# Router matmul with packed hi/lo weights, and reordered TensorE and GpSimd work in the pipelined adaLN block

A Trainium2 kernel in raw Bass, reviewed for correctness before it was run.

## The reference

~~~python
import numpy as np
import jax
import jax.numpy as jnp
def _softmax(x, axis=-1):
    return jax.nn.softmax(x, axis=axis)
def _gelu(x):
    return jax.nn.gelu(x, approximate=True)
def _silu(x):
    return jax.nn.silu(x)
def _sigmoid(x):
    return jax.nn.sigmoid(x)
def _layernorm(x, axis=-1, eps=1e-05):
    m = jnp.mean(x, axis=axis, keepdims=True)
    v = jnp.var(x, axis=axis, keepdims=True)
    return (x - m) / jnp.sqrt(v + eps)
def _scatter_add(tgt, idx, src, axis=0):
    return tgt.at[idx].add(src)
def _segment_sum(src, seg, n):
    return jax.ops.segment_sum(src, seg, n)
kernel_name = 'mk_adaln_d1_jaxref_r8_1b7f66'
def setup_inputs(seed: int=0):
    np.random.seed(seed)
    _w = jnp.asarray
    def _L0_attn_setup():
        import jax, jax.numpy as jnp
        import numpy as np
        B, T, C = (2, 256, 128)
        DIM, H = (128, 16)
        HD = DIM // H
        key = jax.random.key(seed)
        ks = jax.random.split(key, 6)
        s_in = 1.0 / np.sqrt(C)
        s_proj = 1.0 / np.sqrt(DIM)
        return {'x': jax.random.normal(ks[0], (B, T, C), dtype=jnp.float32), 'Wqkv': jax.random.normal(ks[1], (C, 3 * DIM), dtype=jnp.float32) * s_in, 'bqkv': jnp.zeros((3 * DIM,), dtype=jnp.float32), 'r_sigma': jnp.float32(0.1), 'Wproj': jax.random.normal(ks[2], (DIM, C), dtype=jnp.float32) * s_proj, 'bproj': jnp.zeros((C,), dtype=jnp.float32)}
    _L0_attn_in = _L0_attn_setup()
    def _L0_ffn_setup():
        import jax, jax.numpy as jnp
        import numpy as np
        B, T, D_IN, D_OUT = (4, 256, 128, 128)
        N_EXPERTS, N_ACTIVE = (8, 2)
        key = jax.random.key(seed)
        k1, k2, k3, k4, k5 = jax.random.split(key, 5)
        s_in = 1.0 / np.sqrt(D_IN)
        x = jax.random.normal(k1, (B, T, D_IN), dtype=jnp.float32)
        w_router = jax.random.uniform(k2, (N_EXPERTS, D_IN), jnp.float32, -s_in, s_in)
        b_router = jax.random.uniform(k3, (N_EXPERTS,), jnp.float32, -s_in, s_in)
        w_experts = jax.random.uniform(k4, (N_EXPERTS, D_OUT, D_IN), jnp.float32, -s_in, s_in)
        b_experts = jax.random.uniform(k5, (N_EXPERTS, D_OUT), jnp.float32, -s_in, s_in)
        return {'x': x, 'w_router': w_router, 'b_router': b_router, 'w_experts': w_experts, 'b_experts': b_experts}
    _L0_ffn_in = _L0_ffn_setup()
    _L0_c = _w((lambda *s: np.random.randn(*s).astype(np.float32) * 0.05)(16, 128))
    _L0_wmod = _w((lambda *s: np.random.randn(*s).astype(np.float32) * 0.05)(128, 6 * 128) * 128 ** (-0.5))
    _d = {'L0_attn_x': _L0_attn_in['x'], 'L0_attn_Wqkv': _L0_attn_in['Wqkv'], 'L0_attn_bqkv': _L0_attn_in['bqkv'], 'L0_attn_r_sigma': _L0_attn_in['r_sigma'], 'L0_attn_Wproj': _L0_attn_in['Wproj'], 'L0_attn_bproj': _L0_attn_in['bproj'], 'L0_ffn_w_router': _L0_ffn_in['w_router'], 'L0_ffn_b_router': _L0_ffn_in['b_router'], 'L0_ffn_w_experts': _L0_ffn_in['w_experts'], 'L0_ffn_b_experts': _L0_ffn_in['b_experts'], 'L0_c': _L0_c, 'L0_wmod': _L0_wmod}
    _x0 = _d['L0_attn_x']
    _d['L0_attn_x'] = jax.random.normal(jax.random.fold_in(jax.random.key(seed), 1), (16, 256, 128), dtype=_x0.dtype)
    del _x0
    return _d
def reference(L0_attn_x, L0_attn_Wqkv, L0_attn_bqkv, L0_attn_r_sigma, L0_attn_Wproj, L0_attn_bproj, L0_ffn_w_router, L0_ffn_b_router, L0_ffn_w_experts, L0_ffn_b_experts, L0_c, L0_wmod):
    def _L0_attn_ref(x, Wqkv, bqkv, r_sigma, Wproj, bproj):
        import jax, jax.numpy as jnp
        import numpy as np
        B, T, C = (2, 256, 128)
        DIM, H = (128, 16)
        HD = DIM // H
        b, t, c = x.shape
        qkv = x @ Wqkv + bqkv
        qkv = qkv.reshape(b, t, 3, H, HD).transpose(2, 0, 3, 1, 4)
        q, k, v = (qkv[0], qkv[1], qkv[2])
        qn = jnp.sum(q * q, axis=-1)
        kn = jnp.sum(k * k, axis=-1)
        dot = jnp.einsum('bhid,bhjd->bhij', k, q)
        dist2 = kn[..., :, None] + qn[..., None, :] - 2.0 * dot
        Kmat = jnp.exp(-dist2 * r_sigma)
        out = jnp.einsum('bhij,bhjd->bhid', Kmat, v)
        out = out.transpose(0, 2, 1, 3).reshape(b, t, DIM)
        return out @ Wproj + bproj
    def _L0_ffn_ref(x, w_router, b_router, w_experts, b_experts):
        import jax, jax.numpy as jnp
        import numpy as np
        B, T, D_IN, D_OUT = (4, 256, 128, 128)
        N_EXPERTS, N_ACTIVE = (8, 2)
        gamma = jax.nn.softmax(jnp.einsum('btd,ed->bte', x, w_router) + b_router, axis=-1)
        _, expert_ids = jax.lax.top_k(gamma, N_ACTIVE)
        mask = (expert_ids[..., None] == jnp.arange(N_EXPERTS)).any(axis=-2)
        y_all = jnp.einsum('btd,eod->bteo', x, w_experts) + b_experts
        y = jnp.einsum('bte,bteo->bto', mask.astype(x.dtype), y_all)
        return y
    x = L0_attn_x
    mod = (_silu(L0_c) @ L0_wmod).reshape(L0_c.shape[0], 6, 1, -1)
    sa, ca, ga, sb, cb, gb = (mod[:, 0], mod[:, 1], mod[:, 2], mod[:, 3], mod[:, 4], mod[:, 5])
    ga = (2 * (ga >= 0) - 1) * jnp.maximum(jnp.abs(ga), 0.25)
    gb = (2 * (gb >= 0) - 1) * jnp.maximum(jnp.abs(gb), 0.25)
    h = _layernorm(x, axis=-1) * (1 + ca) + sa
    x = x + ga * _L0_attn_ref(h, L0_attn_Wqkv, L0_attn_bqkv, L0_attn_r_sigma, L0_attn_Wproj, L0_attn_bproj)
    h = _layernorm(x, axis=-1) * (1 + cb) + sb
    x = x + gb * _L0_ffn_ref(h, L0_ffn_w_router, L0_ffn_b_router, L0_ffn_w_experts, L0_ffn_b_experts)
    return x
_drawn_inputs = setup_inputs
def setup_inputs(seed=0):
    import zlib
    import numpy as np
    out = dict(_drawn_inputs(seed))
    spreads = {'L0_attn_bqkv': (0.0, 0.1), 'L0_attn_bproj': (0.0, 0.614)}
    factors = {'L0_ffn_b_experts': 8.0}
    for name, (base, spread) in spreads.items():
        noise = np.random.default_rng([zlib.crc32(name.encode()), seed]).standard_normal(out[name].shape)
        drawn = base * np.exp(spread * noise) if base else spread * noise
        out[name] = jnp.asarray(drawn.astype(out[name].dtype))
    for name, factor in factors.items():
        out[name] = (out[name] * factor).astype(out[name].dtype)
    return out
~~~

## The kernel before

This version passed the check below.

Parts that the change does not touch are left out, as marked.

~~~python
from contextlib import ExitStack
import concourse.bass as bass
from concourse import mybir
F32 = mybir.dt.float32
F32R = mybir.dt.float32r
U32 = mybir.dt.uint32
ALU = mybir.AluOpType
ACT = mybir.ActivationFunctionType
AX = mybir.AxisListType
LN_EPS = 1e-5
GATE_MIN = 0.25
WARM = 20
LOOK = 5
def adaln_block(nc, x, w_qkv, b_qkv, sigma, w_proj, b_proj, w_router, b_router, w_experts, b_experts, cond, w_mod, out):
    NB, T, C = x.shape
    P = 128
    NT = T // P
    NE = w_router.shape[0]
    HD = 8
    H = C // HD
    R = 4
    G = H // R
    ROWS = P // R
    VBLK = 160
    NC = 4
    EC = NE // NC
    RB = 3 * C + NE
    U = 4
    STEPS = NE * NT
    NP = 4
    NQKV = 3 * C
    NW = NE * C + NE
    xv = x.rearrange("b (p t) c -> b p (t c)", t=NT)
    ov = out.rearrange("b (p t) c -> b p (t c)", t=NT)
    cb_dram = nc.dram_tensor("cb_rows", [NB, NQKV], F32).ap()
    rb_dram = nc.dram_tensor("rb_rows", [NB, RB], F32).ap()
    fb_dram = nc.dram_tensor("fb_rows", [NB, NE * C], F32).ap()
    with ExitStack() as ctx:
        def sb(name, shape, dt=F32):
            return ctx.enter_context(nc.sbuf_tensor(name, shape, dt))
        def sem(name):
            return ctx.enter_context(nc.semaphore(name))
        scores = ctx.enter_context(nc.psum_tensor("scores", [P, R, NT * T], F32))
        att_ps = ctx.enter_context(nc.psum_tensor("att_ps", [P, 512], F32))
        work = [ctx.enter_context(nc.psum_tensor(f"work{i}", [P, 512], F32)) for i in range(3)]
        x_all = sb("x_all", [P, NB, NT * C])
        cb_all = sb("cb_all", [P, NB, NQKV])
        rb_all = sb("rb_all", [P, NB, RB])
        fb_all = sb("fb_all", [2 * NE, NB, C], F32R)
        ident = sb("ident", [P, P])
        ident_r = sb("ident_r", [P, P], F32R)
        wq_hi = sb("wq_hi", [P, NQKV], F32R)
        wq_lo = sb("wq_lo", [P, NQKV], F32R)
        we_hi = sb("we_hi", [P, NW], F32R)
        we_lo = sb("we_lo", [P, NW], F32R)
        wproj_sb = sb("wproj_sb", [P, C])
        scale_col = sb("scale_col", [P, 2, NB])
        sig = sb("sig", [P, 3])
        expo = sb("expo", [P, NT])
        eps = sb("eps", [P, NT])
        slot_e = sb("slot_e", [P, NT, 2, NE])
        stats = sb("stats", [P, 2, NT, 6])
        mv = sb("mv", [P, 2, NT, 2])
        ve = sb("ve", [P, 2, NT])
        rstd = sb("rstd", [P, 2, NT])
        xn = sb("xn", [P, 2, NT * C])
        h1_hi = sb("h1_hi", [P, T], F32R)
        h1_lo = sb("h1_lo", [P, T], F32R)
        qk = sb("qk", [P, 2, NT, C])
        sq = sb("sq", [P, 2, NT, C])
# ... lines 71 to 185 left out
        att_ok = sem("att_ok")
        wg_h = sem("wg_h")
        wg_ok = sem("wg_ok")
        xp_ok = sem("xp_ok")
        proj_ps = sem("proj_ps")
        x1_ok = sem("x1_ok")
        ln2_bn = sem("ln2_bn")
        ln2_mv = sem("ln2_mv")
        ln2_ve = sem("ln2_ve")
        ln2_rstd = sem("ln2_rstd")
        x2n_ok = sem("x2n_ok")
        h2_ps = sem("h2_ps")
        h2_hi_ok = sem("h2_hi_ok")
        h2_ok = sem("h2_ok")
        r_ps = sem("r_ps")
        logit_ok = sem("logit_ok")
        top_ok = sem("top_ok")
        topi_ok = sem("topi_ok")
        eq_ok = sem("eq_ok")
        mask_ok = sem("mask_ok")
        m_ps = sem("m_ps")
        m_sb = sem("m_sb")
        fbb_ok = sem("fbb_ok")
        b_ps = sem("b_ps")
        acc_init = sem("acc_init")
        f_ps = sem("f_ps")
        acc_step = sem("acc_step")
        gated_ok = sem("gated_ok")
        res_ok = sem("res_ok")
        stk_q = stk[:, 0:NT * H * ROWS].rearrange("p (h w) -> p h w", w=ROWS)
        stk_k = stk[:, NT * H * ROWS:2 * NT * H * ROWS].rearrange("p (h w) -> p h w", w=ROWS)
        stk_qk = stk[:, :].rearrange("p (a n) -> p a n", a=2)
        NQ = 3 * HD
# ... lines 219 to 241 left out
        def _(sp):
            sp.dma_start(c_sb[:, 0, :], cond).then_inc(ld_c, 16)
            sp.dma_start(w_mod_sb[:, :], w_mod).then_inc(ld_mod, 16)
            sp.dma_start(x_all[:, 0:2, :], xv[0:2].rearrange("b p n -> p b n")).then_inc(ld_x0, 16)
            sp.dma_start(sig[:, 0:1], sigma.partition_broadcast(P)).then_inc(ld_sig, 16)
            sp.dma_start(we_sb[:, :, :], w_experts.rearrange("e o d -> o e d")).then_inc(ld_we, 16)
            sp.dma_start(wr_sb[:, :], w_router).then_inc(ld_wr, 16)
            sp.dma_start(be16[:, 0:NE * C], b_experts.rearrange("e o -> (e o)").partition_broadcast(NB)).then_inc(ld_be, 16)
            sp.dma_start(be16[:, NE * C:NW], b_router.partition_broadcast(NB)).then_inc(ld_br, 16)
            sp.wait_ge(cb_sb, 1)
            sp.dma_start(cb_dram, cb16[:, :]).then_inc(st_cb, 16)
# ... lines 253 to 262 left out
            sp.wait_ge(st_rb, 16)
            sp.dma_start(rb_all[:, 0:LOOK, :], rb_dram[0:LOOK].partition_broadcast(P)).then_inc(rows_in, 16)
            sp.dma_start(cb_all[:, 2:LOOK, :], cb_dram[2:LOOK].partition_broadcast(P)).then_inc(rows_in, 16)
            def store(b):
                sp.wait_ge(res_ok, b + 1)
                sp.dma_start(ov[b], x_all[:, b, :]).then_inc(stored, 16)
            with sp.Fori(0, NB - LOOK, 1) as b:
                sp.wait_ge(rows_in, 48 * b + 48)
                n = b + LOOK
                sp.dma_start(x_all[:, n, :], xv[n]).then_inc(rows_in, 16)
                sp.dma_start(cb_all[:, n, :], cb_dram[n].partition_broadcast(P)).then_inc(rows_in, 16)
                sp.dma_start(rb_all[:, n, :], rb_dram[n].partition_broadcast(P)).then_inc(rows_in, 16)
                store(b)
            with sp.Fori(NB - LOOK, NB, 1) as b:
# ... lines 277 to 279 left out
        def _(pool):
            nc.gpsimd.memset(ident[:, :], 0.0).then_inc(ident_z, 1)
            nc.gpsimd.memset(lo_rows[:, :], 0.0).then_inc(ident_z, 1)
            pool.wait_ge(ident_z, 2)
            nc.gpsimd.affine_select(out=ident[:, :], in_=ident[:, :], compare_op=ALU.not_equal, fill=1.0, base=0,
                                    pattern=[[-1, P]], channel_multiplier=1).then_inc(ident_ok, 1)
            nc.gpsimd.affine_select(out=lo_rows[:, :], in_=lo_rows[:, :], compare_op=ALU.is_ge, fill=-1.0, base=NE - 1,
                                    pattern=[[0, 1]], channel_multiplier=-1).then_inc(const_ok, 1)
            nc.gpsimd.memset(expo[:, :], -0.5).then_inc(expo_ok, 1)
            nc.gpsimd.memset(eps[:, :], LN_EPS).then_inc(expo_ok, 1)
            nc.gpsimd.memset(stk[:, :].bitcast(F32), 0.0).then_inc(const_ok, 1)
            nc.gpsimd.memset(vpad[:, :, :, :, :].rearrange("p a t r n -> p (a t r n)"), 0.0).then_inc(const_ok, 1)
            nc.gpsimd.iota(slot_e[:, :, :, :], [[0, NT], [0, 2], [1, NE]], base=0, channel_multiplier=0,
                           allow_small_or_imprecise_dtypes=True).then_inc(const_ok, 1)
            pool.wait_ge(const_ok, 4)
            nc.gpsimd.memset(stk_q[:, :, NQ + 2:NQ + 4].bitcast(F32), 1.0).then_inc(const_ok, 1)
            nc.gpsimd.memset(stk_k[:, :, NQ:NQ + 2].bitcast(F32), 1.0).then_inc(const_ok, 1)
            def rsqrt(n, b, bn, ve_ok, done):
                wait_apart(pool, bn, b + 1)
                nc.gpsimd.tensor_tensor(ve[:, n, :], mv[:, n, :, 1], eps[:, :], ALU.add).then_inc(ve_ok, 1)
                wait_apart(pool, ve_ok, b + 1)
                nc.gpsimd.tensor_tensor(rstd[:, n, :], ve[:, n, :], expo[:, :], ALU.pow).then_inc(done, 1)
            def step(k, par):
                odd = (par + 1) % 2
                if has(k + 2):
                    rsqrt(0, k + 2, ln1_mv, ln1_ve, ln1_rstd)
                if has(k - 3):
                    b = k - 3
                    wait_apart(pool, acc_step, STEPS * (b + 1))
                    for t in range(NT):
                        i = nc.gpsimd.tensor_tensor(gated[:, t * C:(t + 1) * C], acc[:, odd, t, :], rb_all[:, b, 2 * C:3 * C], ALU.mult)
                    i.then_inc(gated_ok, 1)
                    wait_apart(pool, gated_ok, b + 1)
                    nc.gpsimd.tensor_tensor(x_all[:, b, :], x_all[:, b, :], gated[:, :], ALU.add).then_inc(res_ok, 1)
                if has(k - 2):
                    b = k - 2
                    if has(k - 3):
                        wait_apart(pool, b_ps, b)
                    else:
                        pool.wait_ge(fb_ok, 1)
                    nc.gpsimd.tensor_copy(fb_b[:, :], fb_all[:, b, :].bitcast(F32)).then_inc(fbb_ok, 1)
                if has(k - 1):
                    b = k - 1
                    if has(k - 2):
                        wait_apart(pool, wg_ok, b)
                    else:
                        pool.wait_ge(rows_in, 48)
                        pool.wait_ge(ld_proj, 16 * R)
                    nc.gpsimd.tensor_tensor(wg[:, :], wproj_sb[:, :], rb_all[:, b, 0:C], ALU.mult)
                    nc.gpsimd.tensor_tensor(wg_hi[:, odd, :], wproj_sb[:, :], rb_all[:, b, 0:C], ALU.mult).then_inc(wg_h, 1)
                    wait_apart(pool, wg_h, b + 1)
                    nc.gpsimd.tensor_tensor(wg_lo[:, odd, :], wg[:, :], wg_hi[:, odd, :].bitcast(F32), ALU.subtract).then_inc(wg_ok, 1)
                    for t in range(NT):
                        xs = x_all[:, b, t * C:(t + 1) * C]
                        i = nc.gpsimd.tensor_tensor(xs, xs, rb_all[:, b, C:2 * C], ALU.add)
                    i.then_inc(xp_ok, 1)
                if has(k + 1):
                    b = k + 1
                    pool.wait_ge(qk_sb, NT * (b + 1))
                    flat = qk[:, :, :, :].rearrange("p a t c -> p (a t c)")
                    nc.gpsimd.tensor_tensor(sq[:, :, :, :].rearrange("p a t c -> p (a t c)"), flat, flat, ALU.mult).then_inc(sq_ok, 1)
                if has(k - 1):
                    rsqrt(1, k - 1, ln2_mv, ln2_ve, ln2_rstd)
            steps(pool, step)
        @block.scalar
        def _(act):
            act.dma_start(wqkv_sb[:, :], w_qkv).then_inc(ld_qkv, 16)
            act.dma_start(bq16[:, :], b_qkv.partition_broadcast(NB)).then_inc(ld_bq, 16)
            act.dma_start(bp16[:, :], b_proj.partition_broadcast(NB)).then_inc(ld_bp, 16)
            for r in range(R):
                act.dma_start(wproj_sb[r * ROWS:(r + 1) * ROWS, :],
                              w_proj.rearrange("(g r d) n -> r g d n", g=G, r=R)[r]).then_inc(ld_proj, 16)
            act.dma_start(x_all[:, 2:LOOK, :], xv[2:LOOK].rearrange("b p n -> p b n")).then_inc(rows_in, 16)
            act.wait_ge(ld_c, 16)
            nc.scalar.activation(c_sb[:, 1, :], c_sb[:, 0, :], ACT.Exp, scale=-1.0).then_inc(c_exp, 1)
            act.wait_ge(ld_qkv, 16)
            nc.scalar.copy(wq_hi[:, :], wqkv_sb[:, :]).then_inc(wq_hi_ok, 1)
            def expert_weights():
                act.wait_ge(wet_ps, 1)
                nc.scalar.copy(we_t[:, 0:2 * 512], scores[:, 0:2, :].rearrange("p r n -> p (r n)"))
                nc.scalar.copy(we_t[:, NE * C:NW], scores[:, 2, 0:NE]).then_inc(wet_sb, 1)
                act.wait_ge(wet_sb, 1)
                nc.scalar.copy(we_hi[:, :], we_t[:, :]).then_inc(we_hi_ok, 1)
            def exp(k, g, half):
                n = 4 * k + g
                done = (exp_a, exp_b)[half]
                act.wait_ge((qk_a, qk_b)[half], n + 1)
                if not isinstance(n, int) or n >= NP:
                    act.wait_ge(pv_done, n - NP + 1)
                nc.scalar.activation(probs[:, g, 2 * half:2 * half + 2, :], scores[:, 2 * half:2 * half + 2, :], ACT.Exp).then_inc(done, 1)
            def stack_out(b, q, g, bank):
                act.wait_ge(st_ps, 4 * b + g + 1)
                nc.scalar.copy(st_t[:, q, g, :], work[bank][:, :]).then_inc(st_sb, 1)
            def step(k, par):
                odd = (par + 1) % 2
                a, b, c = range(3)
                if has(k):
                    exp(k, 0, 0)
# ... lines 378 to 380 left out
                if has(k - 1):
                    act.wait_ge(pv_done, 4 * k)
                    nc.scalar.copy(o_hi[:, :], att_ps[:, 0:T]).then_inc(att_hi, 1)
                if has(k - 2):
                    act.wait_ge(h2_ps, k - 1)
                    nc.scalar.activation(h2_hi[:, par, :], work[b][:, 0:T], ACT.Identity, scale=col(scale_col[:, 1, :], k - 2)).then_inc(h2_hi_ok, 1)
                if has(k + 1):
                    act.wait_ge(t1_ps, k + 2)
                    nc.scalar.activation(h1_hi[:, :], work[c][:, 0:T], ACT.Identity, scale=col(scale_col[:, 0, :], k + 1)).then_inc(t1_hi, 1)
                if has(k):
                    exp(k, 1, 0)
# ... lines 392 to 394 left out
                if has(k - 2):
                    act.wait_ge(m_ps, k - 1)
                    nc.scalar.copy(mask_t[:, :], work[a][0:2 * NE, T:2 * T]).then_inc(m_sb, 1)
                if has(k):
                    exp(k, 2, 1)
                if has(k + 1):
# ... lines 401 to 403 left out
                    elif isinstance(k, int) and k == -1:
                        act.wait_ge(sig_ok, 2)
                        act.wait_ge(const_ok, 6)
                    act.wait_ge(qk_sb, NT * (n + 1))
                    nc.scalar.copy(hi_rows_k, twice(1)).then_inc(part_k, 1)
                if has(k - 2):
                    act.wait_ge(b_ps, k - 1)
                    nc.scalar.copy(acc[:, par, :, :].rearrange("p t c -> p (t c)"), work[a][:, 0:NT * C]).then_inc(acc_init, 1)
                if has(k + 1):
                    nc.scalar.activation(hi_rows_q, twice(0), ACT.Identity, scale=sig[:, 1:2]).then_inc(part_q, 1)
# ... lines 414 to 423 left out
        def _(dve):
            v = nc.vector
            dve.wait_ge(c_exp, 1)
            v.tensor_scalar(c_sb[:, 1, :], c_sb[:, 1, :], 1.0, None, ALU.add).then_inc(c_den, 1)
            dve.wait_ge(c_den, 1)
            v.reciprocal(c_sb[:, 2, :], c_sb[:, 1, :]).then_inc(c_rec, 1)
            dve.wait_ge(c_rec, 1)
            v.tensor_tensor(c_sb[:, 1, :], c_sb[:, 0, :], c_sb[:, 2, :], ALU.mult).then_inc(c_silu, 1)
            dve.wait_ge(ct_ps, 1)
            v.tensor_copy(s_t[:, :], work[0][:, 0:NB]).then_inc(ct_sb, 1)
            v.tensor_copy(ident_r[:, :], ident[:, :]).then_inc(ident_r_ok, 1)
            dve.wait_ge(mod_ps, 1)
            mod_cols = work[1][:, 0:4 * NB].rearrange("p (m b) -> p m b", m=4)
            v.tensor_copy(shift_col[:, :, :], mod_cols[:, 0:4:2, :]).then_inc(mod_sb, 1)
            v.tensor_scalar(scale_col[:, :, :], mod_cols[:, 1:4:2, :], 1.0, None, ALU.add).then_inc(mod_sb, 1)
            dve.wait_ge(wq_hi_ok, 1)
            v.tensor_tensor(wq_lo[:, :], wqkv_sb[:, :], wq_hi[:, :].bitcast(F32), ALU.subtract).then_inc(wq_ok, 1)
            dve.wait_ge(ld_sig, 16)
            v.tensor_scalar(sig[:, 1:2], sig[:, 0:1], 2.0, None, ALU.mult).then_inc(sig_ok, 1)
            v.tensor_scalar(sig[:, 2:3], sig[:, 0:1], -1.0, None, ALU.mult).then_inc(sig_ok, 1)
            dve.wait_ge(cb_ps, 1)
            dve.wait_ge(ld_bq, 16)
            v.tensor_tensor(cb16[:, :], work[2][0:NB, 0:NQKV], bq16[:, :], ALU.add).then_inc(cb_sb, 1)
            dve.wait_ge(gate_ps, 1)
            gates = scores[0:NB, 3, 0:2 * C].rearrange("b (m c) -> b m c", m=2)
            v.tensor_scalar(g_up[:, :, :], gates, GATE_MIN, None, ALU.max).then_inc(g_step, 1)
            v.tensor_scalar(g_down[:, :, :], gates, -GATE_MIN, None, ALU.min).then_inc(g_step, 1)
            dve.wait_ge(g_step, 2)
            v.scalar_tensor_tensor(g_up[:, :, :], gates, 0.0, g_up[:, :, :], ALU.is_ge, ALU.mult).then_inc(g_step, 1)
            v.scalar_tensor_tensor(g_down[:, :, :], gates, 0.0, g_down[:, :, :], ALU.is_lt, ALU.mult).then_inc(g_step, 1)
            dve.wait_ge(g_step, 4)
            dve.wait_ge(ld_bp, 16)
            v.tensor_tensor(rb16[:, 0:C], g_up[:, 0, :], g_down[:, 0, :], ALU.add).then_inc(g_step, 1)
            v.tensor_tensor(rb16[:, 2 * C:3 * C], g_up[:, 1, :], g_down[:, 1, :], ALU.add).then_inc(gates_ok, 1)
            dve.wait_ge(g_step, 5)
            v.tensor_tensor(rb16[:, C:2 * C], rb16[:, 0:C], bp16[:, :], ALU.mult).then_inc(gates_ok, 1)
            def ln_stats(n, b, bn):
                for t in range(NT):
                    i = v.bn_stats(stats[:, n, t, :], x_all[:, b, t * C:(t + 1) * C])
                i.then_inc(bn, 1)
            def ln_aggregate(n, mv_ok):
                for t in range(NT):
                    i = v.bn_aggr(mv[:, n, t, :], stats[:, n, t, :])
                i.then_inc(mv_ok, 1)
            def normalise(n, dst, b, ready, done):
                dve.wait_ge(ready, b + 1)
                for t in range(NT):
# ... lines 471 to 473 left out
            def split_qk(b):
                q2 = qk[:, 0, :, :].rearrange("p t (h d) -> p (t h) d", d=HD)
                k2 = qk[:, 1, :, :].rearrange("p t (h d) -> p (t h) d", d=HD)
                dve.wait_ge(norm_ok, b + 1)
                v.tensor_scalar(norm_rows(0), norms[:, :, :], sig[:, 2:3], None, ALU.mult).then_inc(norm_hi, 1)
                dve.wait_ge(part_k, b + 1)
                v.tensor_tensor(stk_k[:, :, HD:2 * HD], k2, stk_k[:, :, 0:HD].bitcast(F32), ALU.subtract)
                dve.wait_ge(part_q, b + 1)
                v.scalar_tensor_tensor(stk_q[:, :, 2 * HD:3 * HD], q2, sig[:, 1:2], stk_q[:, :, 0:HD].bitcast(F32), ALU.mult, ALU.subtract)
                dve.wait_ge(norm_hi, b + 1)
                v.scalar_tensor_tensor(norm_rows(1), norms[:, :, :], sig[:, 2:3], norm_rows(0).bitcast(F32), ALU.mult, ALU.subtract).then_inc(stk_ok, 1)
            def bias_qk(n, t, bank):
                v.tensor_tensor(qk[:, :, t, :], work[bank][:, 0:2 * C].rearrange("p (a c) -> p a c", a=2),
                                cb_all[:, n, 0:2 * C].rearrange("p (a c) -> p a c", a=2), ALU.add)
            def bias_v(n, q, t, bank):
                v.tensor_tensor(vpad[:, q, t, :, :].rearrange("p r (g w) -> p r g w", g=G)[:, :, :, 0:HD],
                                work[bank][:, 2 * C:3 * C].rearrange("p (g r d) -> p r g d", r=R, g=G),
                                cb_all[:, n, 2 * C:3 * C].rearrange("p (g r d) -> p r g d", r=R, g=G), ALU.add).then_inc(qk_sb, 1)
            def experts(b, q, c, bank):
                dve.wait_ge(f_ps, NC * b + c + 1)
                for e in range(EC):
                    for t in range(NT):
# ... lines 496 to 498 left out
                        else:
                            dve.wait_ge(acc_step, STEPS * b + j - NT + 1)
                        v.scalar_tensor_tensor(acc[:, q, t, :], work[bank][:, (t * EC + e) * C:(t * EC + e + 1) * C],
                                               mask[:, q, t, 0, EC * c + e:EC * c + e + 1], acc[:, q, t, :],
                                               ALU.mult, ALU.add).then_inc(acc_step, 1)
            def step(k, par):
                odd = (par + 1) % 2
                a, b, c = range(3)
                if has(k + 2):
                    if isinstance(k, int) and k <= 0:
                        dve.wait_ge(*((ld_x0, 16), (ld_x0, 16), (rows_in, 48))[k + 2])
                    elif not isinstance(k, int) or k != 1:
                        wait_apart(dve, rows_in, 48 * k - 48)
                    ln_stats(0, k + 2, ln1_bn)
                    dve.wait_ge(ln1_bn, k + 3)
                if has(k - 3):
                    experts(k - 3, odd, 3, a)
                if has(k + 2):
                    ln_aggregate(0, ln1_mv)
                if has(k - 1):
                    dve.wait_ge(att_hi, k)
                    v.tensor_tensor(o_lo[:, :], att_ps[:, 0:T], o_hi[:, :].bitcast(F32), ALU.subtract).then_inc(att_ok, 1)
                if has(k - 2):
                    dve.wait_ge(h2_hi_ok, k - 1)
                    v.scalar_tensor_tensor(h2_lo[:, par, :], work[b][:, 0:T], col(scale_col[:, 1, :], k - 2), h2_hi[:, par, :].bitcast(F32),
                                           ALU.mult, ALU.subtract).then_inc(h2_ok, 1)
                if has(k + 1):
                    dve.wait_ge(t1_hi, k + 2)
                    v.scalar_tensor_tensor(h1_lo[:, :], work[c][:, 0:T], col(scale_col[:, 0, :], k + 1), h1_hi[:, :].bitcast(F32),
                                           ALU.mult, ALU.subtract).then_inc(t1_ok, 1)
                if has(k - 2):
                    dve.wait_ge(r_ps, k - 1)
                    for t in range(NT):
                        i = v.tensor_tensor(logit[:, t, :], work[a][:, t * NE:(t + 1) * NE], rb_all[:, k - 2, 3 * C:RB], ALU.add)
                    i.then_inc(logit_ok, 1)
                    wait_apart(dve, logit_ok, k - 1)
                    for t in range(NT):
                        i = v.max(top[:, t, :], logit[:, t, :])
                    i.then_inc(top_ok, 1)
                if has(k + 1):
                    if isinstance(k, int) and k == -1:
                        dve.wait_ge(ld_cb0, 16)
                        dve.wait_ge(const_ok, 6)
                    dve.wait_ge(qkv_ps, NT * (k + 1) + 1)
                    bias_qk(k + 1, 0, b)
                if has(k - 2):
                    wait_apart(dve, top_ok, k - 1)
                    for t in range(NT):
                        i = v.max_index(topi[:, t, :], top[:, t, :], logit[:, t, :])
                    i.then_inc(topi_ok, 1)
                if has(k + 1):
                    bias_v(k + 1, odd, 0, b)
                if has(k - 2):
                    dve.wait_ge(topi_ok, k - 1)
                    v.tensor_tensor(eq[:, :, :, :], slot_e[:, :, :, :], topi[:, :, 0:2].unsqueeze(3).broadcast_to([P, NT, 2, NE]),
                                    ALU.is_equal).then_inc(eq_ok, 1)
                    dve.wait_ge(eq_ok, k - 1)
                    v.tensor_tensor(mask[:, par, :, :, :], eq[:, :, 0:1, :].broadcast_to([P, NT, 2, NE]),
                                    eq[:, :, 1:2, :].broadcast_to([P, NT, 2, NE]), ALU.add).then_inc(mask_ok, 1)
                if has(k + 1):
                    dve.wait_ge(qkv_ps, NT * (k + 1) + 2)
# ... lines 560 to 563 left out
                if has(k - 1):
                    n = k - 1
                    dve.wait_ge(proj_ps, n + 1)
                    dve.wait_ge(xp_ok, n + 1)
                    v.tensor_tensor(x_all[:, n, :], work[b][:, 0:NT * C], x_all[:, n, :], ALU.add).then_inc(x1_ok, 1)
                if has(k + 1):
                    dve.wait_ge(sq_ok, k + 2)
                    v.tensor_reduce(norms[:, :, :], sq[:, :, :, :].rearrange("p a t (h d) -> p (a t h) d", d=HD), AX.X, ALU.add).then_inc(norm_ok, 1)
                if has(k - 1):
                    wait_apart(dve, x1_ok, k)
# ... lines 574 to 580 left out
                    experts(k - 2, par, 1, a)
                if has(k - 1):
                    ln_aggregate(1, ln2_mv)
                if has(k - 2):
                    experts(k - 2, par, 2, b)
                if has(k - 1):
                    normalise(1, x2n[:, odd, :], k - 1, ln2_rstd, x2n_ok)
                if isinstance(k, int) and k == 0:
                    dve.wait_ge(ld_fb, 32)
                    v.tensor_copy(fb_h[:, :, :], fb_f32[:, :, :]).then_inc(fb_h_ok, 1)
                    dve.wait_ge(fb_h_ok, 1)
                    v.scalar_tensor_tensor(fb_all[:, :, :], fb_h[:, :, :].bitcast(F32), lo_rows[:, 0:1], fb_f32[:, :, :],
                                           ALU.mult, ALU.add).then_inc(fb_ok, 1)
                if isinstance(k, int) and k == -1:
                    dve.wait_ge(we_hi_ok, 1)
                    v.tensor_tensor(we_lo[:, :], we_t[:, :], we_hi[:, :].bitcast(F32), ALU.subtract).then_inc(we_ok, 1)
                    dve.wait_ge(fb_ps, 1)
                    dve.wait_ge(ld_be, 16)
                    dve.wait_ge(ld_br, 16)
                    for n, w in enumerate((512, 512, NE)):
                        i = v.tensor_tensor(fb16[:, 512 * n:512 * n + w], scores[0:NB, n, 0:w], be16[:, 512 * n:512 * n + w], ALU.add)
                    i.then_inc(fb_sb, 1)
                    dve.wait_ge(fb_sb, 1)
                    dve.wait_ge(gates_ok, 2)
                    v.tensor_copy(rb16[:, 3 * C:RB], fb16[:, NE * C:NW]).then_inc(rb_ok, 1)
            steps(dve, step)
        @block.tensor
        def _(pe):
            pe.wait_ge(ident_ok, 1)
            pe.wait_ge(c_silu, 1)
            pe.transpose(work[0][:, 0:NB], c_sb[:, 1, :], ident[0:NB, 0:NB]).then_inc(ct_ps, 1)
            pe.wait_ge(ct_sb, 1)
            pe.wait_ge(ld_mod, 16)
            for j, m in enumerate((0, 1, 3, 4)):
                i = pe.matmul(work[1][:, j * NB:(j + 1) * NB], w_mod_sb[:, m * C:(m + 1) * C], s_t[:, :], start=True, stop=True)
            i.then_inc(mod_ps, 1)
            for j, m in enumerate((2, 5)):
# ... lines 618 to 620 left out
            pe.wait_ge(ld_qkv, 16)
            pe.matmul(work[2][0:NB, 0:NQKV], shift_col[:, 0, :], wqkv_sb[:, :], start=True, stop=True).then_inc(cb_ps, 1)
            def three(dst, a_hi, a_lo, b_hi, b_lo):
                pe.matmul(dst, a_hi, b_hi, start=True, stop=False)
                pe.matmul(dst, a_lo, b_hi, start=False, stop=False)
                return pe.matmul(dst, a_hi, b_lo, start=False, stop=True)
            def expert_weights():
                pe.wait_ge(ld_we, 16)
                pe.wait_ge(ld_wr, 16)
                for e in range(NE):
                    pe.transpose(scores[:, e // 4, (e % 4) * C:(e % 4 + 1) * C], we_sb[:, e, :], ident[:, :])
                pe.transpose(scores[:, 2, 0:NE], wr_sb[:, :], ident[0:NE, 0:NE]).then_inc(wet_ps, 1)
                pe.wait_ge(wet_sb, 1)
                for n, w in enumerate((512, 512, NE)):
# ... lines 635 to 639 left out
            def qk_scores(k, par, g):
                n = 4 * k + g
                pe.wait_ge(st_sb, 4 * k + g + 1)
                if isinstance(k, int) and k == 0 and g == 0:
                    pe.wait_ge(fb_sb, 1)
# ... lines 645 to 653 left out
            def pv(b, q, g):
                pe.wait_ge(exp_a, 4 * b + g + 1)
                pe.wait_ge(exp_b, 4 * b + g + 1)
                if g == 0:
                    pe.wait_ge(qk_sb, NT * (b + 1))
                    if not isinstance(b, int) or b > 0:
                        pe.wait_ge(att_ok, b)
# ... lines 661 to 671 left out
            def qkv_tile(t, bank):
                i = three(work[bank][:, 0:NQKV], h1_hi[:, t * P:(t + 1) * P], h1_lo[:, t * P:(t + 1) * P], wq_hi[:, :], wq_lo[:, :])
                i.then_inc(qkv_ps, 1)
            def expert_chunk(b, q, c, bank):
                for t in range(NT):
                    ts = slice(t * P, (t + 1) * P)
# ... lines 678 to 680 left out
            def step(k, par):
# ... lines 682 to 685 left out
                if has(k):
                    if has(k - 3):
                        pe.wait_ge(acc_step, STEPS * (k - 3) + 3 * STEPS // NC)
                    elif isinstance(k, int) and k == 2:
                        pe.wait_ge(x1_ok, 1)
                    stack(k, 2, b)
                    pe.wait_ge(st_sb, 4 * k + 1)
                    stack(k, 3, c)
                if has(k - 3):
                    if has(k):
                        pe.wait_ge(st_sb, 4 * k + 2)
                    else:
                        pe.wait_ge(acc_step, STEPS * (k - 3) + 2 * STEPS // NC)
                    expert_chunk(k - 3, odd, 3, a)
                if has(k - 1):
                    pv(k - 1, odd, 3)
                if has(k - 2):
                    pe.wait_ge(x2n_ok, k - 1)
                    if has(k):
                        pe.wait_ge(st_sb, 4 * k + 3)
                    else:
                        pe.wait_ge(acc_step, STEPS * (k - 3) + 3 * STEPS // NC)
                    for t in range(NT):
                        i = pe.transpose(work[b][:, t * P:(t + 1) * P], x2n[:, par, t * C:(t + 1) * C], ident[:, :])
                    i.then_inc(h2_ps, 1)
                if has(k + 1):
                    pe.wait_ge(xn_ok, k + 2)
                    if has(k):
                        pe.wait_ge(st_sb, 4 * k + 4)
                    elif isinstance(k, int) and k == -1:
                        pe.wait_ge(cb_sb, 1)
                    for t in range(NT):
                        i = pe.transpose(work[c][:, t * P:(t + 1) * P], xn[:, odd, t * C:(t + 1) * C], ident[:, :])
                    i.then_inc(t1_ps, 1)
                if has(k):
                    qk_scores(k, par, 1)
                    pv(k, par, 0)
                if has(k - 2):
                    pe.wait_ge(h2_ok, k - 1)
                    if has(k - 3):
                        pe.wait_ge(acc_step, STEPS * (k - 2))
                    else:
                        pe.wait_ge(we_ok, 1)
                    for t in range(NT):
                        i = three(work[a][:, t * NE:(t + 1) * NE], h2_hi[:, par, t * P:(t + 1) * P], h2_lo[:, par, t * P:(t + 1) * P],
                                  we_hi[:, NE * C:NW], we_lo[:, NE * C:NW])
                    i.then_inc(r_ps, 1)
                if has(k + 1):
                    pe.wait_ge(t1_ok, k + 2)
                    if isinstance(k, int) and k == -1:
                        pe.wait_ge(wq_ok, 1)
                        pe.wait_ge(ident_r_ok, 1)
                    qkv_tile(0, b)
                if has(k):
                    qk_scores(k, par, 2)
                if has(k + 1):
                    qkv_tile(1, c)
                if has(k - 2):
                    pe.wait_ge(mask_ok, k - 1)
                    for t in range(NT):
                        i = pe.transpose(work[a][0:2 * NE, T + t * P:T + (t + 1) * P], mask[:, par, t, :, :].rearrange("p a e -> p (a e)"), ident[:, :])
                    i.then_inc(m_ps, 1)
                if has(k - 1):
                    pe.wait_ge(att_ok, k)
                    pe.wait_ge(wg_ok, k)
                    if has(k + 1):
                        pe.wait_ge(qk_sb, NT * (k + 1) + 1)
                    for t in range(NT):
                        i = three(work[b][:, t * C:(t + 1) * C], o_hi[:, t * P:(t + 1) * P], o_lo[:, t * P:(t + 1) * P],
                                  wg_hi[:, odd, :], wg_lo[:, odd, :])
                    i.then_inc(proj_ps, 1)
                if has(k - 2):
                    pe.wait_ge(m_sb, k - 1)
                    pe.wait_ge(fbb_ok, k - 1)
                    for t in range(NT):
                        i = pe.matmul(work[a][:, t * C:(t + 1) * C], mask_t[:, t * P:(t + 1) * P], fb_b[:, :], start=True, stop=True)
                    i.then_inc(b_ps, 1)
                    if has(k + 1):
                        pe.wait_ge(qk_sb, NT * (k + 2))
                    elif has(k):
                        pe.wait_ge(st_sb, 4 * k + 4)
                    expert_chunk(k - 2, par, 0, c)
                if has(k):
                    pv(k, par, 1)
                    qk_scores(k, par, 3)
                if has(k - 2):
                    pe.wait_ge(acc_init, k - 1)
                    expert_chunk(k - 2, par, 1, a)
                    if has(k - 1):
                        pe.wait_ge(x1_ok, k)
                    expert_chunk(k - 2, par, 2, b)
                if isinstance(k, int) and k == -1:
                    expert_weights()
                    warm_up(WARM)
                if has(k + 1):
                    pe.wait_ge(stk_ok, k + 2)
                    if has(k - 2):
                        pe.wait_ge(acc_step, STEPS * (k - 2) + STEPS // NC)
                    stack(k + 1, 0, c)
                if has(k):
                    pv(k, par, 2)
                if has(k + 1):
                    if has(k - 2):
                        pe.wait_ge(acc_step, STEPS * (k - 2) + 2 * STEPS // NC)
                    stack(k + 1, 1, a)
            steps(pe, step)
_INS = ['L0_attn_x', 'L0_attn_Wqkv', 'L0_attn_bqkv', 'L0_attn_r_sigma', 'L0_attn_Wproj', 'L0_attn_bproj',
        'L0_ffn_w_router', 'L0_ffn_b_router', 'L0_ffn_w_experts', 'L0_ffn_b_experts', 'L0_c', 'L0_wmod']
def kernel(**inputs):
# ... lines 795 to 800 left out
    for name in _INS:
# ... lines 802 to 805 left out
        args.append(nc.dram_tensor(f"in_{name}_dram", a.shape, _mybir.dt.from_np(a.dtype), kind="ExternalInput").ap())
    shape = inputs['L0_attn_x'].shape
    args.append(nc.dram_tensor("out_dram", shape, _mybir.dt.float32, kind="ExternalOutput").ap())
# ... lines 809 to 812 left out
~~~

## The change

The router weights move out of the expert weight tiles into `wr_parts`, which holds the rounded half and the remainder side by side. Each token tile then needs two router matmuls instead of three, and VectorE folds the two column groups together before adding the bias. The mask transpose and bias matmul are issued later on TensorE, behind the projection and the first expert chunk, so TensorE waits less on the routing chain. The gated residual on GpSimd moves behind the work that the next attention scores need.

~~~diff
--- before.py
+++ after.py
@@ -50,10 +50,11 @@
         ident = sb("ident", [P, P])
         ident_r = sb("ident_r", [P, P], F32R)
         wq_hi = sb("wq_hi", [P, NQKV], F32R)
         wq_lo = sb("wq_lo", [P, NQKV], F32R)
-        we_hi = sb("we_hi", [P, NW], F32R)
-        we_lo = sb("we_lo", [P, NW], F32R)
+        we_hi = sb("we_hi", [P, NE * C], F32R)
+        we_lo = sb("we_lo", [P, NE * C], F32R)
+        wr_parts = sb("wr_parts", [P, 2 * NE], F32R)
         wproj_sb = sb("wproj_sb", [P, C])
         scale_col = sb("scale_col", [P, 2, NB])
         sig = sb("sig", [P, 3])
         expo = sb("expo", [P, NT])
@@ -197,8 +198,9 @@
         h2_ps = sem("h2_ps")
         h2_hi_ok = sem("h2_hi_ok")
         h2_ok = sem("h2_ok")
         r_ps = sem("r_ps")
+        lsum_ok = sem("lsum_ok")
         logit_ok = sem("logit_ok")
         top_ok = sem("top_ok")
         topi_ok = sem("topi_ok")
         eq_ok = sem("eq_ok")
@@ -302,16 +304,8 @@
             def step(k, par):
                 odd = (par + 1) % 2
                 if has(k + 2):
                     rsqrt(0, k + 2, ln1_mv, ln1_ve, ln1_rstd)
-                if has(k - 3):
-                    b = k - 3
-                    wait_apart(pool, acc_step, STEPS * (b + 1))
-                    for t in range(NT):
-                        i = nc.gpsimd.tensor_tensor(gated[:, t * C:(t + 1) * C], acc[:, odd, t, :], rb_all[:, b, 2 * C:3 * C], ALU.mult)
-                    i.then_inc(gated_ok, 1)
-                    wait_apart(pool, gated_ok, b + 1)
-                    nc.gpsimd.tensor_tensor(x_all[:, b, :], x_all[:, b, :], gated[:, :], ALU.add).then_inc(res_ok, 1)
                 if has(k - 2):
                     b = k - 2
                     if has(k - 3):
                         wait_apart(pool, b_ps, b)
@@ -337,8 +331,16 @@
                     b = k + 1
                     pool.wait_ge(qk_sb, NT * (b + 1))
                     flat = qk[:, :, :, :].rearrange("p a t c -> p (a t c)")
                     nc.gpsimd.tensor_tensor(sq[:, :, :, :].rearrange("p a t c -> p (a t c)"), flat, flat, ALU.mult).then_inc(sq_ok, 1)
+                if has(k - 3):
+                    b = k - 3
+                    wait_apart(pool, acc_step, STEPS * (b + 1))
+                    for t in range(NT):
+                        i = nc.gpsimd.tensor_tensor(gated[:, t * C:(t + 1) * C], acc[:, odd, t, :], rb_all[:, b, 2 * C:3 * C], ALU.mult)
+                    i.then_inc(gated_ok, 1)
+                    wait_apart(pool, gated_ok, b + 1)
+                    nc.gpsimd.tensor_tensor(x_all[:, b, :], x_all[:, b, :], gated[:, :], ALU.add).then_inc(res_ok, 1)
                 if has(k - 1):
                     rsqrt(1, k - 1, ln2_mv, ln2_ve, ln2_rstd)
             steps(pool, step)
         @block.scalar
@@ -358,9 +360,10 @@
                 act.wait_ge(wet_ps, 1)
                 nc.scalar.copy(we_t[:, 0:2 * 512], scores[:, 0:2, :].rearrange("p r n -> p (r n)"))
                 nc.scalar.copy(we_t[:, NE * C:NW], scores[:, 2, 0:NE]).then_inc(wet_sb, 1)
                 act.wait_ge(wet_sb, 1)
-                nc.scalar.copy(we_hi[:, :], we_t[:, :]).then_inc(we_hi_ok, 1)
+                nc.scalar.copy(we_hi[:, :], we_t[:, 0:NE * C])
+                nc.scalar.copy(wr_parts[:, 0:NE], we_t[:, NE * C:NW]).then_inc(we_hi_ok, 1)
             def exp(k, g, half):
                 n = 4 * k + g
                 done = (exp_a, exp_b)[half]
                 act.wait_ge((qk_a, qk_b)[half], n + 1)
@@ -527,11 +530,11 @@
                     v.scalar_tensor_tensor(h1_lo[:, :], work[c][:, 0:T], col(scale_col[:, 0, :], k + 1), h1_hi[:, :].bitcast(F32),
                                            ALU.mult, ALU.subtract).then_inc(t1_ok, 1)
                 if has(k - 2):
                     dve.wait_ge(r_ps, k - 1)
-                    for t in range(NT):
-                        i = v.tensor_tensor(logit[:, t, :], work[a][:, t * NE:(t + 1) * NE], rb_all[:, k - 2, 3 * C:RB], ALU.add)
-                    i.then_inc(logit_ok, 1)
+                    v.tensor_reduce(logit[:, :, :], work[a][:, 0:NT * 2 * NE].rearrange("p (t i e) -> p t e i", t=NT, i=2), AX.X, ALU.add).then_inc(lsum_ok, 1)
+                    dve.wait_ge(lsum_ok, k - 1)
+                    v.tensor_tensor(logit[:, :, :], logit[:, :, :], rb_all[:, k - 2, 3 * C:RB].unsqueeze(1).broadcast_to([P, NT, NE]), ALU.add).then_inc(logit_ok, 1)
                     wait_apart(dve, logit_ok, k - 1)
                     for t in range(NT):
                         i = v.max(top[:, t, :], logit[:, t, :])
                     i.then_inc(top_ok, 1)
@@ -592,9 +595,10 @@
                     v.scalar_tensor_tensor(fb_all[:, :, :], fb_h[:, :, :].bitcast(F32), lo_rows[:, 0:1], fb_f32[:, :, :],
                                            ALU.mult, ALU.add).then_inc(fb_ok, 1)
                 if isinstance(k, int) and k == -1:
                     dve.wait_ge(we_hi_ok, 1)
-                    v.tensor_tensor(we_lo[:, :], we_t[:, :], we_hi[:, :].bitcast(F32), ALU.subtract).then_inc(we_ok, 1)
+                    v.tensor_tensor(we_lo[:, :], we_t[:, 0:NE * C], we_hi[:, :].bitcast(F32), ALU.subtract)
+                    v.tensor_tensor(wr_parts[:, NE:2 * NE], we_t[:, NE * C:NW], wr_parts[:, 0:NE].bitcast(F32), ALU.subtract).then_inc(we_ok, 1)
                     dve.wait_ge(fb_ps, 1)
                     dve.wait_ge(ld_be, 16)
                     dve.wait_ge(ld_br, 16)
                     for n, w in enumerate((512, 512, NE)):
@@ -726,10 +730,11 @@
                         pe.wait_ge(acc_step, STEPS * (k - 2))
                     else:
                         pe.wait_ge(we_ok, 1)
                     for t in range(NT):
-                        i = three(work[a][:, t * NE:(t + 1) * NE], h2_hi[:, par, t * P:(t + 1) * P], h2_lo[:, par, t * P:(t + 1) * P],
-                                  we_hi[:, NE * C:NW], we_lo[:, NE * C:NW])
+                        dst = work[a][:, 2 * NE * t:2 * NE * (t + 1)]
+                        pe.matmul(dst, h2_hi[:, par, t * P:(t + 1) * P], wr_parts[:, :], start=True, stop=False)
+                        i = pe.matmul(dst[:, 0:NE], h2_lo[:, par, t * P:(t + 1) * P], wr_parts[:, 0:NE], start=False, stop=True)
                     i.then_inc(r_ps, 1)
                 if has(k + 1):
                     pe.wait_ge(t1_ok, k + 2)
                     if isinstance(k, int) and k == -1:
@@ -739,13 +744,8 @@
                 if has(k):
                     qk_scores(k, par, 2)
                 if has(k + 1):
                     qkv_tile(1, c)
-                if has(k - 2):
-                    pe.wait_ge(mask_ok, k - 1)
-                    for t in range(NT):
-                        i = pe.transpose(work[a][0:2 * NE, T + t * P:T + (t + 1) * P], mask[:, par, t, :, :].rearrange("p a e -> p (a e)"), ident[:, :])
-                    i.then_inc(m_ps, 1)
                 if has(k - 1):
                     pe.wait_ge(att_ok, k)
                     pe.wait_ge(wg_ok, k)
                     if has(k + 1):
@@ -754,18 +754,23 @@
                         i = three(work[b][:, t * C:(t + 1) * C], o_hi[:, t * P:(t + 1) * P], o_lo[:, t * P:(t + 1) * P],
                                   wg_hi[:, odd, :], wg_lo[:, odd, :])
                     i.then_inc(proj_ps, 1)
                 if has(k - 2):
-                    pe.wait_ge(m_sb, k - 1)
-                    pe.wait_ge(fbb_ok, k - 1)
-                    for t in range(NT):
-                        i = pe.matmul(work[a][:, t * C:(t + 1) * C], mask_t[:, t * P:(t + 1) * P], fb_b[:, :], start=True, stop=True)
-                    i.then_inc(b_ps, 1)
+                    pe.wait_ge(mask_ok, k - 1)
+                    for t in range(NT):
+                        i = pe.transpose(work[a][0:2 * NE, T + t * P:T + (t + 1) * P], mask[:, par, t, :, :].rearrange("p a e -> p (a e)"), ident[:, :])
+                    i.then_inc(m_ps, 1)
+                if has(k - 2):
                     if has(k + 1):
                         pe.wait_ge(qk_sb, NT * (k + 2))
                     elif has(k):
                         pe.wait_ge(st_sb, 4 * k + 4)
                     expert_chunk(k - 2, par, 0, c)
+                    pe.wait_ge(m_sb, k - 1)
+                    pe.wait_ge(fbb_ok, k - 1)
+                    for t in range(NT):
+                        i = pe.matmul(work[a][:, t * C:(t + 1) * C], mask_t[:, t * P:(t + 1) * P], fb_b[:, :], start=True, stop=True)
+                    i.then_inc(b_ps, 1)
                 if has(k):
                     pv(k, par, 1)
                     qk_scores(k, par, 3)
                 if has(k - 2):
~~~

## The check

The check is the build for the chip, then a run in the instruction-level simulator with its race detector on. The run must end, and the outputs must be finite and agree with the reference within bounds. The ways it can end:

A. it passes
B. a data race: two accesses to the same memory (SBUF, PSUM or DRAM) that nothing orders, a PSUM bank conflict among them
C. a semaphore race: a wait that different increments can meet, or an increment or clear that is not ordered with a wait and can change what the wait sees
D. deadlock or hang: instructions wait on each other for ever, whether the build finds the cycle, the simulator stops, or the run times out
E. NaN or inf turns up in an output or on the way
F. wrong values: finite, but they differ from the reference by more than the check allows
G. a read of memory that was never written or still holds another tile's data, or an access out of bounds
H. the build refuses the kernel: no space, an operand or instruction that the hardware rules do not allow, or a check of the builder such as low-precision accumulation
I. the chip stops the program with an error

## The review, before the run

**Router PSUM (least trusted).** For tile t, `dst` is `work[a][:, 16t:16t+16]`.
- The first matmul (`start=True`) writes all 16 columns: hi·hi in 0:8 and hi·lo in 8:16. The second (`start=False`) adds lo·hi onto columns 0:8, whose bits the first one set.
- Tile 1's `start=True` clears bits over the whole bank, but tile 0 is finished by then and its data stays. This is the zero-region rule on the Trainium skill's PSUM page.
- Columns 8:16 never see `stop=True`. The same page says `last_mm` acts like a plain accumulate, so the values are right. Only a per-column group check in the tool could object.
- Before the write, `acc_step >= STEPS*(k-2)` shows that chunk 3 of batch k-3 has left bank a. At k=2 the earlier `st_sb >= 4k+3` wait covers the stack copy out of that bank.

**Fold.** Columns 0:32 are all written, and "p (t i e) -> p t e i" gives [P,2,8,2] with steps 16, 1, 8. Reducing X yields [P,2,8], the shape of `logit`. The in-place bias add waits on `lsum_ok >= k-1`, which is incremented once per batch. The previous batch's `max_index` is closed by `topi_ok`. The bias operand is [P,8] broadcast over t. The sum has the same three terms as before.

**Weights.** ACT writes `we_hi`, then `wr_parts[:, 0:8]` with `we_hi_ok`. DVE writes `we_lo`, then `wr_parts[:, 8:16]` with `we_ok`. PE waits on `we_ok` at k=2, before first use. Incrementing only on the last of several in-order instructions is already the kernel's pattern. The visible router slice of the shortened tiles is gone, and the expert chunks need only 1024 columns. SBUF use is unchanged: two tiles lose 32 B per partition each and `wr_parts` takes 64 B.

**Moved mask and bias matmuls.**
- PE order is now proj, mask transposes, chunk 0 into c, bias matmul into a.
- The transposes wait on `mask_ok`, which follows the logit read, so bank a is free. ACT's copy of `mask_t` is closed by `m_sb` before the bias matmul. Chunk 0 uses another bank.
- `mask_t` is not rewritten early: the next `m_ps` follows this bias matmul in PE order.
- In the tail (k=16, 17) chunk 0 has neither the `qk_sb` nor the `st_sb` wait. `mask_ok` still precedes it and places it after DVE's previous step, so the old contents of c are consumed.

**Deadlock on PE, ACT and DVE.**
- ACT blocks at `m_ps`. PE reaches it after proj, which needs `att_ok`, `wg_ok` and `qk_sb >= 2k+3`; none depends on the mask copy.
- Chunk 0 needs `qk_sb >= 2k+4`, which DVE reaches without `b_ps`.
- DVE's chunk 0 waits for `acc_init`, hence `b_ps`. PE then waits only on `m_sb` and `fbb_ok`, which come from ACT and Pool, not on DVE's chunk 0.
- `qk_scores(k, par, 3)` needs group 2's exponentials, which follow the mask copy that is already satisfied.

**GpSimd move.**
- The gated residual needs `acc_step >= 16(k-2)`, reached early in DVE's step.
- `acc[:, odd]` is rewritten by `acc_init` only in step k+1, behind `fbb_ok`. Pool increments that after the gated multiply, whose completion it awaited through `gated_ok`.
- The old early `acc_step` wait also ordered `x_all[:, k-1]` updates after DVE's layernorm reads. `rsqrt(0, k+2)` still gives that order. From k=14 the previous step's `rsqrt(1, ...)` does.
- The same `ln2_mv` wait orders `wg_hi`/`wg_lo` reuse two steps later. `fb_b` reuse is ordered by `b_ps`.
- SP issues the next load after `res_ok`. DVE step k needs `res_ok >= k-3`, produced in Pool step k-1 before `rsqrt(1)`. DVE's `normalise(1, ...)` waits for that anyway, so there is no cycle.

**Numerics.** The order of the sum does not shift: hi·hi, then lo·hi, then hi·lo, then the bias. A top-2 flip would need a gap near 1e-6 among 4096 tokens, which is unlikely.

Chances: A 81%, B 5%, C 1%, D 4%, E 1%, F 3%, G 1%, H 3%, I 1%.

Forecast: A.

## The result

The version failed with a data race.

~~~text
RaceCondition: Single-core race (core 0)
WRITE(gated) without proper synchronization with prior op READ(gated) which is Pool instruction #237, but this WRITE is only synchronized with Pool instructions through #236.
Prior Instruction I-758 :  PL TensorTensor wait:S[gated_ok]>=15 out=[dt.float32@x_all_set+3584:[[4096, 128], [1, 256]]] in=[dt.float32@x_all_set+3584:[[4096, 128], [1, 256]], dt.float32@gated_set:[[256, 128], [1, 256]]] op=AluOpType.add  update:S[res_ok]++1
Current Instruction I-761 :  PL TensorTensor wait:S[acc_step]>=256 out=[dt.float32@gated_set:[[256, 128], [1, 128]]] in=[dt.float32@acc_set+256:[[512, 128], [1, 128]], dt.float32@rb_all_set+6136:[[6272, 128], [1, 128]]] op=AluOpType.mult 
~~~

## The repair

A later version passed the same check. Against the failing version:

~~~diff
--- before.py
+++ after.py
@@ -329,18 +329,20 @@
                     i.then_inc(xp_ok, 1)
                 if has(k + 1):
                     b = k + 1
                     pool.wait_ge(qk_sb, NT * (b + 1))
                     flat = qk[:, :, :, :].rearrange("p a t c -> p (a t c)")
                     nc.gpsimd.tensor_tensor(sq[:, :, :, :].rearrange("p a t c -> p (a t c)"), flat, flat, ALU.mult).then_inc(sq_ok, 1)
                 if has(k - 3):
                     b = k - 3
                     wait_apart(pool, acc_step, STEPS * (b + 1))
+                    if not has(k - 1):
+                        pool.wait_ge(res_ok, b)
                     for t in range(NT):
                         i = nc.gpsimd.tensor_tensor(gated[:, t * C:(t + 1) * C], acc[:, odd, t, :], rb_all[:, b, 2 * C:3 * C], ALU.mult)
                     i.then_inc(gated_ok, 1)
                     wait_apart(pool, gated_ok, b + 1)
                     nc.gpsimd.tensor_tensor(x_all[:, b, :], x_all[:, b, :], gated[:, :], ALU.add).then_inc(res_ok, 1)
                 if has(k - 1):
                     rsqrt(1, k - 1, ln2_mv, ln2_ve, ln2_rstd)
             steps(pool, step)
         @block.scalar
~~~

## Why

**The buffer.** `gated` has no parity index: every batch writes `gated[:, t * C:(t + 1) * C]` and then reads `gated[:, :]` in the add to `x_all`. The next batch's multiplies must therefore be ordered after the previous add's read. Neither version has a wait written for that. In both, the order comes as a by-product of other waits, and the change removed the by-product for the last batch.

**Which trip.** STEPS = 8·2 = 16. The current instruction waits for acc_step >= 256 = 16·16, so b = 15 and k = 18. The prior one waits for gated_ok >= 15 and adds at x_all offset 3584 = 14·256, so b = 14 and k = 17.

**Pool's code at the end, after the change.**
- At k = 17, with 16 batches, `has(k + 2)`, `has(k + 1)` and `has(k - 1)` are all false. What remains is the `fb_b` copy for batch 15, then two multiplies, a `gated_ok` wait, and the add for batch 14. The trailing `rsqrt(1, k - 1, ...)` is absent.
- At k = 18 only the gated block is left, so its first multiply is the next Pool compute instruction after that add.

**The numbers in the message.** The `gated_ok >= 15` wait proves Pool complete through the second multiply, #236. The add is #237. The only later wait is `acc_step >= 256`. It reaches back through VectorE and TensorE to `pe.wait_ge(fbb_ok, k - 1)`, which at k = 17 asks for 16, the `fb_b` copy of batch 15. That copy now stands before the add in Pool order, so it says nothing about #237.

**Why the earlier version passed.** There the gated block stood above the `fb_b` copy. At k = 17 the copy came after the add, so the same chain from `acc_step >= 256` to `fbb_ok` 16 covered the add, given in-order completion on Pool. Moving the block below the copy turned that round.

**Why earlier batches are safe after the change.** For k = 4 to 17, the previous step ends with `rsqrt(1, k - 2, ...)`. That helper does `wait_apart(pool, ve_ok, b + 1)` on an increment made by a Pool instruction later than the add. Pool thereby learns that the add is complete. At k = 18 this would have to be `rsqrt(1, 16)`, which does not exist.

**The repair.** The added lines are `if not has(k - 1):` and `pool.wait_ge(res_ok, b)`. The add of batch b-1 raises `res_ok` to b, so at k = 18 the wait for 15 is exactly the completion of #237. This is a cure: it waits on the completion of the very read that conflicts. It cannot deadlock, because the increment comes from an earlier Pool instruction that does not depend on this wait. The guard is also true at k = 17, where the wait for 14 is redundant because `rsqrt(1, 15)` at k = 16 already covers batch 13. Nothing else in the repair differs.

**The rest of the change.** The router packing and the TensorE reordering have nothing to do with this message, and the repaired version keeps them and passes.

**Not settled.** The bodies of `has`, `steps` and `wait_apart` are not printed; the account takes `has(n)` as 0 <= n < 16, which agrees with the message. That the checker credits the `fbb_ok` chain is inferred from the earlier version's pass and was not shown directly.

## On a chip

Probably only the checker objects. The Trainium skill's GPSIMD Engine Reference says each Q7 core serves the same 16 partitions of every instruction and starts the next one after finishing its share, and both instructions here cover all 128 partitions, so the core that overwrites `gated` is the one that read it. The page gives no explicit guarantee for a write after a read, and no chip run is shown.

## The review in hindsight

The review gave B 5%. Its GpSimd section followed `acc`, `x_all`, `wg_hi`/`wg_lo` and `fb_b`, but never asked who orders the reuse of `gated`, the buffer inside the moved block.

The nearest step is "Pool increments that after the gated multiply, whose completion it awaited through `gated_ok`." That is true and closes `acc`, but it stops at the multiply. The add that follows still reads `gated`, and nothing was checked between that add and the next batch's multiply.

The review also named the call whose `ve_ok` wait covers this in the steady state, "From k=14 the previous step's `rsqrt(1, ...)` does", but used that call for `x_all` and, through its `ln2_mv` wait, for `wg_hi`/`wg_lo`, not for `gated`. It worked the tail (k=16, 17) for TensorE and, beyond that remark about k=14, not for Pool. Listing Pool's blocks under their `has` guards at k = 17 and 18 would have shown the add followed by the next multiply with just the `acc_step` wait written between them. It would also have shown that the `fb_b` copy had moved ahead of the add.

## What to carry to other kernels

When a block moves within one engine's stream, list every single-buffered tile it writes and find the wait that proves the previous trip's last read complete. Such an order is often a by-product of an unrelated wait, and it is lost when the instruction behind that wait no longer follows the read and no other wait covers it. Repeat the search for the drain steps of a software pipeline, where guarded blocks drop out and take their waits with them. A wait on the reading instruction's own completion semaphore makes the order explicit.
